# A change to a kernel

A Trainium2 kernel in raw Bass. Each change is traced through the code before it is run; then its result is given, and at the end why.

## The inputs

From the reference program:

~~~python
kernel_name = 'mk_cond_resid_d4_seqx_r4_0da226'
~~~

The reference program's inputs, by name, type and shape:

~~~text
x: float32 [2, 1024, 256]
cond_64: float32 [2, 64]
fside_16xSxS_0: float32 [16, 1024, 1024]
mask_BxS_bf1: bool [2, 1024]
mask_BxS_bk0: bool [2, 1024]
L0_cond_g_norm: float32 [256]
L0_cond_Wq: float32 [256, 1024]
L0_cond_Wkv: float32 [256, 128]
L0_cond_q_scale: float32 [64]
L0_cond_k_scale: float32 [64]
L0_cond_null_attn_bias: float32 [16]
L0_cond_w0: float32 [1, 256]
L0_cond_b0: float32 [256]
L0_cond_g0: float32 [256]
L0_cond_w1: float32 [256, 256]
L0_cond_b1: float32 [256]
L0_cond_g1: float32 [256]
L0_cond_w2: float32 [256, 16]
L0_cond_b2: float32 [16]
L0_cond_Wout: float32 [1024, 256]
L0_cond_g_out: float32 [256]
L1_cond_g_in: float32 [256]
L1_cond_null_attn_bias: float32 [16]
L1_cond_Wq: float32 [256, 1024]
L1_cond_Wkv: float32 [256, 128]
L1_cond_Wo: float32 [1024, 256]
L1_cond_g_out: float32 [256]
L2_cond_wt: float32 [8, 256]
L2_cond_wg: float32 [8, 64]
L2_cond_w_gate: float32 [8, 256, 128]
L2_cond_w_up: float32 [8, 256, 128]
L2_cond_w_down: float32 [8, 128, 256]
L2_cond_sw_gate: float32 [256, 256]
L2_cond_sw_up: float32 [256, 256]
L2_cond_sw_down: float32 [256, 256]
L3_cond_wt: float32 [8, 256]
L3_cond_wg: float32 [8, 64]
L3_cond_w_gate: float32 [8, 256, 128]
L3_cond_w_up: float32 [8, 256, 128]
L3_cond_w_down: float32 [8, 128, 256]
L3_cond_sw_gate: float32 [256, 256]
L3_cond_sw_up: float32 [256, 256]
L3_cond_sw_down: float32 [256, 256]
~~~

## The kernel

This version passes the check below. Parts that the changes do not touch are left out, as marked.

~~~python
import concourse.bass as bass
from concourse import mybir
from contextlib import ExitStack
F32 = mybir.dt.float32
F16 = mybir.dt.float16
I32 = mybir.dt.int32
U8 = mybir.dt.uint8
ALU = mybir.AluOpType
ACT = mybir.ActivationFunctionType
AX = mybir.AxisListType.X
P = 128
B, S, D = 2, 1024, 256
H, DH = 16, 64
INNER = H * DH
TILES = S // P
KC = D // P
HU = 4
HG = H // HU
UNITS = HG * B
STEPS = 2 * TILES
UW = HU * DH
E, M = 8, 128
SM = 256
G = 64
CHUNK = 4
TURNED = 2
CHUNKS = B * TILES // CHUNK
EB = E + SM // M
WS = 256.0
BIG = 60000.0
NEG = -1.0e30
EPS = 1e-5
TAB = S + P
class Plan:
    def __init__(self):
        self.steps = STEPS * UNITS * HU
        self.groups = []
        self.first_group = []
        for n in range(self.steps):
            self.first_group.append(len(self.groups))
            nk = self.tile(n) + 1 - (TURNED if self.turned(n) else 0)
            first = nk if nk <= 2 else (nk + 1) // 2
            self.groups.append((n, 0, first))
            if first < nk:
                self.groups.append((n, first, nk - first))
        self.first_group.append(len(self.groups))
        self.turn_count = [0]
        for n in range(self.steps):
            self.turn_count.append(self.turn_count[-1] + self.turned(n))
    def tile(self, n):
        return (n // (UNITS * HU)) % TILES
    def by_turns(self, n):
        return self.layer(n) == 1 and self.tile(n) >= TILES // 2
    def turned(self, n):
        return 0 <= n < self.steps and n % HU < HU - 1 and self.by_turns(n)
    def turns(self, n):
        return self.turn_count[n + 1]
    def layer(self, n):
        return n // (UNITS * HU * TILES)
    def unit(self, n):
        return n // HU
    def of(self, n):
        return range(self.first_group[n], self.first_group[n + 1])
    def at(self, n):
        return list(self.of(n)) if 0 <= n < self.steps else []
    def groups_done(self, n):
        return self.first_group[n + 1]
def model(nc, a, out):
    plan = Plan()
    N = plan.steps
    ctx = ExitStack()
    with ctx:
        def sb(name, shape, dt=F32):
            return ctx.enter_context(nc.sbuf_tensor(name, shape, dt))
        def pb(name, shape):
            return ctx.enter_context(nc.psum_tensor(name, shape, F32))
        def sem(name):
            return ctx.enter_context(nc.semaphore(name))
        table = nc.dram_tensor("rel_table", (H, TAB), F32).ap()
        x = sb("x", [P, B * TILES, D])
        bias = sb("bias", [P, 2, HU, S])
        moe_w = sb("moe_w", [P, 7680])
        wq = [sb(f"wq{i}", [P, 2, KC, INNER], F16) for i in range(2)]
        wkv = [sb(f"wkv{i}", [P, 2, KC, 2 * DH], F16) for i in range(2)]
        wo = [sb(f"wo{i}", [P, 2, INNER // P, D], F16) for i in range(2)]
        stage = sb("stage", [P, 2, 2048])
        k_a = [sb(f"k_a{i}", [P, B, S], F16) for i in range(2)]
        k_b = [sb(f"k_b{i}", [P, B, S], F16) for i in range(2)]
        v_s = [sb(f"v_s{i}", [P, B * TILES, 2, DH], F16) for i in range(2)]
        q_a = sb("q_a", [P, 2, HU * P], F16)
        q_b = sb("q_b", [P, 2, HU * P], F16)
        q_f = sb("q_f", [P, 2, UW])
        q_n = q_f[:, 0:1, :]
        q_16 = sb("q_16", [P, 2, HU, 2, DH], F16)
        q_sq = q_f[:, 1, :].rearrange("p (h d) -> p h d", h=HU)
        q_ss = sb("q_ss", [P, HU])
        q_r2 = sb("q_r", [P, 2, HU])
        xt = sb("xt", [P, 2, 2, B, KC, P], F16)
        xn = sb("xn", [P, B, D])
        st6 = sb("st6", [P, B, 6])
        mv = sb("mv", [P, B, 2])
        rstd = sb("rstd", [P, B])
        k_d = sb("k_d", [P, B, 2 * DH])
        k_sq = sb("k_sq", [P, B, DH])
        k_ss = sb("k_ss", [P, B])
        k_r = sb("k_r", [P, B])
        biased = sb("biased", [P, 2, S])
        probs = sb("probs", [P, 2, S])
        p_hi = sb("p_hi", [P, 4, 4 * P], F16)
        p_lo = sb("p_lo", [P, 4, 4 * P], F16)
        p_16 = q_f[:, :, :].rearrange("p a n -> p (a n)").bitcast(F16)\
            .rearrange("p (a h n) -> p a h n", a=2, h=2)
        p_t = sb("p_t", [P, 2, 2 * TURNED, P], F16)
        neg_null = sb("neg_null", [P, 4, HU])
        neg_max = sb("neg_max", [P, 2, HU])
        rows = sb("rows", [P, 2, HU])
        d_null = sb("d_null", [P, HU])
        p_null = sb("p_null", [P, HU])
        denom = sb("denom", [P, HU])
        r_den = sb("r_den", [P, HU])
        o_null = sb("o_null", [P, HU, DH])
        o_raw = sb("o_raw", [P, HU, DH])
        o_n = sb("o_n", [P, HU, DH])
        o_16 = sb("o_16", [P, 2, UW], F16)
        ot = sb("ot", [P, 2, UW // P, P], F16)
        ident16 = sb("ident16", [P, P], F16)
        y_acc = sb("y_acc", [P, B, D])
        y_st = sb("y_st", [P, 6])
        y_mv = sb("y_mv", [P, 2])
        y_rs = sb("y_rs", [P, 1])
        y_s = sb("y_s", [P, D])
        ident = sb("ident", [P, P])
        mhalf = sb("mhalf", [P, 16])
        k_scale = sb("k_scale", [P, DH])
        q_scale = sb("q_scale", [P, DH])
        null_b = [sb(f"null_b{i}", [P, H]) for i in range(2)]
        null_k = sb("null_k", [P, DH])
        null_kd = o_raw[:, 3, :]
        w_nk = [sb(f"w_nk{i}", [P, 2, KC, H], F16) for i in range(2)]
        w_nkf = sb("w_nkf", [P, KC, H])
        null_p = moe_w[:, 1536:1536 + INNER]
        null_t = sb("null_t", [P, 2, B, H])
        null_v = sb("null_v", [P, DH])
# ... lines 144 to 148 left out
        mask8 = probs[:, 0, :].bitcast(U8).rearrange("p (l n) -> p l n", l=2)
        ones64 = moe_w[0:G, 6240:6368]
        w1_sb = moe_w[:, 2560:3072].rearrange("p (k n) -> p k n", k=KC)
        w2_sb = moe_w[:, 3072:3104].rearrange("p (k n) -> p k n", k=KC)
        b2_sb = sb("b2_sb", [H, 1])
        rel_i = sb("rel_i", [P, TILES], I32)
# ... lines 155 to 163 left out
        g_rows = o_raw[0:3 * KC, 0:2, :].rearrange("p h d -> p (h d)")
        rh = moe_w[:, 0:512].rearrange("p (k n) -> p k n", k=2)
        re = moe_w[:, 512:1024].rearrange("p (k n) -> p k n", k=2)
        rht = moe_w[:, 1024:1536].rearrange("p (c k n) -> p c k n", c=KC, k=2)
        rvec = moe_w[:, 3104:4128].rearrange("p (v n) -> p v n", v=4)
        junk = moe_w[:, 4128:4384]
        turned_re = re.rearrange("p c n -> p (c n)").rearrange("p (c n) -> p c n", c=KC)
        tab = moe_w[0:H, 4384:4384 + TAB]
        xr = moe_w[:, 7168:7680].bitcast(F16).rearrange("p (a b c n) -> p a b c n", a=2, b=B, c=KC)
        wt_n = moe_w[0:E, 5536:6048].rearrange("p (l n) -> p l n", l=2)
        wg_n = moe_w[0:E, 6048:6176].rearrange("p (l n) -> p l n", l=2)
        cond_n = moe_w[0:B, 6176:6240]
        wt_s = sb("wt_s", [P, 2, 2, KC, E], F16)
        wt_f = sb("wt_f", [P, 2, KC, E])
        wg_t = sb("wg_t", [G, 2, E])
        cond_t = sb("cond_t", [G, B])
        cond_b = moe_w[0:G, 6368:6624].rearrange("p (b n) -> p b n", b=B)
        lg_half = sb("lg_half", [P, 2, B, E])
        place = sb("place", [P, E])
        mx_hi, mx_lo = (t_[:, :, :].rearrange("p a (k n) -> p a k n", k=KC) for t_ in (k_a[0], k_b[0]))
        gates = o_null[:, :, :].rearrange("p h d -> p (h d)").rearrange("p (i t e) -> p i t e", t=CHUNK, e=E)
        gl = [gates[:, i] for i in range(6)]
# ... lines 186 to 190 left out
        h_hi, h_lo = p_hi, p_lo
        moe_h = [moe_w[:, :].bitcast(F16),
                 bias[:, :, :, :].rearrange("p a h n -> p (a h n)")[:, 0:7680].bitcast(F16)]
        def moe_view(layer, hl, off, n):
            base = 2 * off_base[off]
            size = off_size[off]
            return moe_h[layer][:, base + hl * size: base + hl * size + n]
# ... lines 198 to 206 left out
        def halves_first(u):
            return u // UNITS % TILES >= TILES // 2
        def queries_by_dma(u):
            return u >= 0
        def query_turns(u):
            return sum(queries_by_dma(i) for i in range(u + 1))
        def pair_turns(u):
            return sum(queries_by_dma(i) for i in range(u % 2, u + 1, 2))
        def by_dma(u):
            return u // UNITS >= TILES + TILES // 2
        def dma_turns(u):
            return sum(by_dma(i) for i in range(u + 1))
        def pe_turns(u):
            return u + 1 - dma_turns(u)
        def halves_last(u):
            return sum(not halves_first(i) for i in range(u))
        def outputs_read(eng, u):
            if by_dma(u):
                eng.wait_ge(s_turn, 16 * dma_turns(u))
            else:
                eng.wait_ge(s["ot"], pe_turns(u))
        def heads(t, e):
            return t.rearrange("p (c e q) -> p e c q", e=2, q=P)[:, e]
        def null_of(u):
            if u < NU // 2:
                return neg_null[:, u % 4, :]
            T, at_ = divmod(u, UNITS)
            return null_t[:, T % 2, at_ % B, at_ // B * HU:(at_ // B + 1) * HU]
        def free_banks(n):
            return 0 <= n < N - 4 and all(plan.tile(i) < TILES // 2 for i in range(n + 1, n + 4))
        def banks(n):
            if free_banks(n):
                return sc[1][:, 512:1024] if n % HU == 0 else aux, sc[n % 2][:, 512:1024]
            return aux, tp[0] if n < 0 else aux
        def sems(part, names):
            return {name: sem(part + "_" + name) for name in names.split()}
        setup = sems("setup", """mhalf ident ident16 rel place ones penalty big nss nrinv
                    mt gt cb lg lgh half vec var root u tanh h pt t mm mid stats rstd n tanh2 h2
# ... lines 245 to 258 left out
        s_queries = [sem(f"queries_turned{i}") for i in range(2)]
        s_split = sem("probs_split")
        s_probs = [sem(f"probs_turned{i}") for i in range(2)]
        s_pv_turned = sem("pv_turned")
        s_bias = [sem(f"bias_in{i}") for i in range(2)]
        s_stage = [sem(f"stage_in{i}") for i in range(2)]
        s_in = {name: sem("in_" + name) for name in ("x", "x1", "rel", "gain", "w1", "w2", "head", "late", "mask", "moe")}
        def bcast(ap, n):
            return bass.AP(ap.tensor, ap.offset, [[0, P], [1, n]])
        def turned(t):
            dims = [list(d) for d in t.ap]
            step_, n_ = dims[-1]
            dims[-1] = [-step_, n_]
            return bass.AP(t.tensor, t.offset + (n_ - 1) * step_, dims)
        def flat(t):
            names_ = {3: "p a b -> p (a b)", 4: "p a b c -> p (a b c)"}
            return t.rearrange(names_[len(t.shape)]) if len(t.shape) > 2 else t
# ... lines 276 to 285 left out
            def ends(name):
                return moe_view(i, 0, name, sizes[name]), moe_view(i, 1, name, sizes[name])
# ... lines 288 to 298 left out
        PIECE = 256
        pieces = []
        job_end = []
        for jn, (_, ends_, gain, per) in enumerate(jobs):
            for hi, lo, at, size in ends_:
# ... lines 304 to 307 left out
                for c in starts:
                    w = min(step, size - c)
                    pieces.append((jn, hi[:, c:c + w], lo[:, c:c + w], at + c, w, gain,
                                   (at + c) // per if gain is not None else 0))
            job_end.append(len(pieces))
        stage_value = []
        so_far = [0, 0]
# ... lines 315 to 317 left out
        def kv_acts(T):
            return 5 * min(T + 1, TILES) + 3 * max(0, T + 1 - TILES)
        def load_at(jn):
            return 4 * (jn - 3) + 1 + (TILES * HG // 2 if jn >= 6 else 0)
        def y_adds(u):
            T, at_ = divmod(u, UNITS)
            return T * (UNITS - B) + max(0, at_ - B + 1)
        def load_job(eng, jn):
            if jn >= 2:
                eng.wait_ge(job_done, job_end[jn - 2])
            if jn in (3, 6):
                eng.wait_ge(s["wnk"], jn // 3)
            for src, at_, (c, n_) in jobs[jn][0]:
                eng.dma_start(stage[:, jn % 2, at_:at_ + c * n_].rearrange("p (c n) -> p c n", c=c),
                              src).then_inc(s_stage[jn % 2], 16)
        def turn_outputs(eng, u):
            if not by_dma(u):
                return
            eng.wait_ge(s["o_n"], u + 1)
            eng.wait_ge(s["y"], u)
            eng.dma_start_transpose(ot[:, :, :, :].rearrange("p h c q -> p (h c) q"),
                                    o_16[:, :, :].rearrange("p h n -> p (h n)")).then_inc(s_turn, 16)
        def turn_queries(eng, u):
            if not (u < NU and queries_by_dma(u)):
                return
            eng.wait_ge(s["q_low"], query_turns(u))
            if u >= 2:
                eng.wait_ge(s["scores"], HU * (u - 1))
            eng.dma_start_transpose(q_a[:, u % 2, :].rearrange("p (h q) -> p h q", q=P),
                                    q_16[:, u % 2, :, :, :].rearrange("p h e d -> p (h e d)")).then_inc(s_queries[u % 2], 16)
        def turn_probs(eng, n):
            if not plan.turned(n):
                return
            c = plan.turns(n) - 1
            eng.wait_ge(s_split, c + 1)
            if c >= 2:
                eng.wait_ge(s_pv_turned, c - 1)
            eng.dma_start_transpose(p_t[:, c % 2, :, :],
                                    p_16[:, c % 2, :, :].rearrange("p h n -> p (h n)")).then_inc(s_probs[c % 2], 16)
        def write_table(eng, r):
            c0 = (TILES - 2 - 2 * r) * P
            w = 2 * P if r else TAB - c0
            if r == 0:
                eng.wait_ge(setup["pad"], 1)
            eng.wait_ge(setup["tab"], r + 1)
            eng.dma_start(table[:, c0:c0 + w], tab[:, c0:c0 + w]).then_inc(table_in, 16)
        def load_bias(eng, g):
            step, hg = g // HG, g % HG
            layer, t = step // TILES, step % TILES
            w = P * (t + 1)
            if g >= 2:
                eng.wait_ge(s["biased"], UNITS // HG * HU * (g - 1))
            if layer == 0:
                if g % (2 * HG) == 0:
                    eng.wait_ge(table_in, 16 * (g // (2 * HG) + 1))
                src = bass.AP(table.tensor, hg * HU * TAB + (TILES - 1 - t) * P, [[1, P], [TAB, HU], [1, w]])
            else:
                src = a["fside_16xSxS_0"][hg * HU:(hg + 1) * HU, t * P:(t + 1) * P, 0:w]\
                    .rearrange("h p j -> p h j")
            eng.dma_start(bias[:, g % 2, :, 0:w], src).then_inc(s_bias[g % 2], 16)
        HEAD_LOADS = 5
        LATE_LOADS = 3
        NU = N // HU
        U0 = NU // 2
        STEP_N = UNITS * HU
        FIRST, LAST = -20, N + 8
        LINE, ACTIVE, TURN, MIX, SCALE, TURN2, OUT = range(7)
        ROUND = {0: (LINE, 0), 1: (LINE, 1), 6: (ACTIVE, 0), 7: (TURN, 0), 8: (MIX, 0), 11: (MIX, 1),
                 14: (SCALE, 0), 19: (TURN2, 0), 20: (OUT, 0)}
        TANH_AT, ROOT_AT = 2, 12
        IDLE_TURNS = {-7: 4, -5: 8, -4: 2, -3: 2, -2: 2, -1: 2}
        def in_round(n):
            r, at_ = n // STEP_N + 1, n % STEP_N
            return (r, *ROUND[at_]) if 1 <= r <= 3 and at_ in ROUND else (0, None, 0)
        def round_at(n, at_):
            return n // STEP_N + 1 if n % STEP_N == at_ and 0 <= n < 3 * STEP_N else 0
        def first_banks(cn):
            return (sc[0][:, 0:512], sc[0][:, 512:1024]) if cn == 0 else (op[:, :], aux[:, :])
        def logit_bank(cn):
            return sc[1][:, 0:CHUNK * E] if cn == 0 else aux[:, 0:CHUNK * E]
        def gate_step(en, cn):
            return en - (EB * (cn - 1) + (3 if cn == 1 else 1)) if 1 <= cn < 2 * CHUNKS else -1
# ... lines 400 to 476 left out
        def _(pool):
            gp = nc.gpsimd
            chain = [0]
            def link(ins):
                chain[0] += 1
                ins.then_inc(pool_chain, 1)
                pool.wait_ge(pool_chain, chain[0])
# ... lines 484 to 497 left out
            def rel_root():
                pool.wait_ge(setup["var"], 1)
                for c0, c1 in ((TILES - 2, TILES), (0, TILES - 2)):
                    gp.tensor_tensor(rel_rs[:, c0:c1], rel_v[:, c0:c1], mhalf[:, c0:c1], ALU.pow)\
                        .then_inc(setup["root"], 1)
            def row_rstd(r):
                pool.wait_ge(setup["stats"], r + 1)
                link(gp.tensor_scalar(r_rs[:, :], r_mv[:, :, 1], EPS, 0.0, ALU.add, ALU.add))
                gp.tensor_tensor(r_rs[:, :], r_rs[:, :], mhalf[:, 0:2], ALU.pow).then_inc(setup["rstd"], 1)
            def low_half(n):
                jn, hi, lo, at_, w, gain, gc = pieces[n]
                pool.wait_ge(setup["half"], (2, 4 if at_ % INNER < UW else 6, 7 + at_ // 1024)[jn])
                gp.tensor_tensor(lo, stage[:, jn % 2, at_:at_ + w], hi, ALU.subtract).then_inc(job_done, 1)
            def piece(n):
                jn, hi, lo, at_, w, gain, gc = pieces[n]
                pool.wait_ge(s_stage[jn % 2], stage_value[jn])
                src = stage[:, jn % 2, at_:at_ + w]
                if gain is None:
                    link(gp.tensor_scalar(src, src, WS, 1.0, ALU.mult, ALU.mult))
                else:
                    link(gp.tensor_scalar(src, src, g_in[gain][:, gc:gc + 1], WS, ALU.mult, ALU.mult))
                link(gp.tensor_copy(hi, src))
                gp.tensor_tensor(lo, src, hi, ALU.subtract).then_inc(job_done, 1)
            split = [0]
            def split_to(n):
                while split[0] < n:
                    piece(split[0])
                    split[0] += 1
            def lo_of(en):
                pool.wait_ge(f["h_hi"], en + 1)
                gp.tensor_tensor(h_lo[:, en % 4, :], h_f[:, en % 2, :], h_hi[:, en % 4, :], ALU.subtract)\
                    .then_inc(f["h_lo"], 1)
            def query_copy(u):
                if queries_by_dma(u):
                    pool.wait_ge(s_queries[u % 2], 16 * pair_turns(u))
                    gp.tensor_copy(q_b[0:DH, u % 2, :], q_a[0:DH, u % 2, :]).then_inc(s["q_dup"], 1)
                else:
                    pool.wait_ge(s["q_hi"], 2 * (u + 1))
                    gp.tensor_copy(q_a[0:DH, u % 2, :], q_b[0:DH, u % 2, :]).then_inc(s["q_dup"], 1)
                pool.wait_ge(s["q_dup"], u + 1)
            def split_probs(n):
                if not plan.turned(n):
                    return
                c = plan.turns(n) - 1
                w = P * (plan.tile(n) + 1)
                p_f = probs[:, n % 2, w - TURNED * P:w]
                pool.wait_ge(s["probs"], n + 1)
                if c >= 2:
                    pool.wait_ge(s_probs[c % 2], 16 * (c // 2))
                link(gp.tensor_copy(p_16[:, c % 2, 0, :], p_f))
                gp.tensor_tensor(p_16[:, c % 2, 1, :], p_f, p_16[:, c % 2, 0, :], ALU.subtract).then_inc(s_split, 1)
            def low_to(n):
                while split[0] < n:
                    low_half(split[0])
                    split[0] += 1
            pool.wait_ge(setup["mhalf"], 1)
            for n in range(FIRST, LAST):
                m, k = divmod(n, HU)
                if n == -15:
                    rel_root()
                    low_to(job_end[0])
                if n == -13:
                    pool.wait_ge(s_in["head"], 16 * HEAD_LOADS)
                    pool.wait_ge(s_in["mask"], 2 * 16)
                    pool.wait_ge(job_done, split[0])
                    pool.wait_ge(setup["root"], 2)
                    for i in range(2):
                        gp.tensor_scalar(k_b[i][DH:P, :, :].rearrange("p b n -> p (b n)"), mask8[DH:P, i, :],
                                         -1.0, BIG, ALU.add, ALU.mult).then_inc(setup["penalty"], 1)
                    pool.wait_ge(setup["penalty"], 2)
                if n == -12:
                    pool.wait_ge(setup["nss"], 1)
                    link(gp.tensor_tensor(null_r[:, :], null_r[:, :], mhalf[:, 0:1], ALU.pow))
                    gp.tensor_scalar(null_r[:, :], null_r[:, :], 1e12, 1.0, ALU.min, ALU.mult)\
                        .then_inc(setup["nrinv"], 1)
                    low_to(job_end[0] + KC)
                    row_rstd(0)
                if round_at(n, ROOT_AT):
                    row_rstd(round_at(n, ROOT_AT))
                split_probs(n)
                if k == 1 and 1 <= m <= NU:
# ... lines 579 to 585 left out
                    if halves_first(u):
                        link(last)
                        o_f = o_n[:, :, :].rearrange("p h d -> p (h d)")
                        link(gp.tensor_copy(o_16[:, 0, :], o_f))
                        last = gp.tensor_tensor(o_16[:, 1, :], o_f, o_16[:, 0, :], ALU.subtract)
                    last.then_inc(s["o_n"], 1)
                if k == 2 and 0 <= m + 3 < U0:
# ... lines 593 to 609 left out
                if k == 3 and -2 <= m < 0:
                    pool.wait_ge(s["q_nd"], m + 4)
                    pool.wait_ge(job_done, split[0])
                    query_copy(m + 2)
                if k == 3 and 0 <= m < NU:
                    u = m
                    pool.wait_ge(s["probs"], HU * (u + 1))
                    gp.tensor_tensor(d_null[:, :], neg_max[:, u % 2, :], null_of(u), ALU.subtract)\
                        .then_inc(s["d_null"], 1)
                    if m + 2 < NU:
# ... lines 620 to 630 left out
                if k == 3 and 0 <= m + 2 < U0:
# ... lines 632 to 635 left out
                    link(gp.tensor_tensor(null_of(u), null_t[:, T % 2, at_ % B, hs], q_r2[:, u % 2, :], ALU.mult))
                    gp.tensor_tensor(null_of(u), null_of(u), null_b[0][:, hs], ALU.subtract).then_inc(s["null"], 1)
                for T in range(STEPS):
                    n0 = T * STEP_N
# ... lines 640 to 660 left out
                if n == N + 6:
                    lo_of(1)
                for p_ in range(STEPS * B):
                    T, bt = divmod(p_, B)
                    mu = T * UNITS + (HG - 1) * B + bt
                    if n == HU * (mu + 2) + 1:
                        pool.wait_ge(s["y_st"], p_ + 1)
                        link(gp.tensor_scalar(y_rs[:, :], y_mv[:, 1:2], EPS, 0.0, ALU.add, ALU.add))
                        gp.tensor_tensor(y_rs[:, :], y_rs[:, :], mhalf[:, 0:1], ALU.pow).then_inc(s["y_rs"], 1)
                    if n == HU * (mu + 2) + 3:
                        pool.wait_ge(s["y_n"], p_ + 1)
                        if p_ == 0:
                            pool.wait_ge(s_in["late"], 16 * LATE_LOADS)
                        y_t = y_acc[:, bt, :]
                        link(gp.tensor_tensor(y_t, y_t, g_out[T // TILES][:, :], ALU.mult))
                        x_t = x[:, bt * TILES + T % TILES, :]
                        gp.tensor_tensor(x_t, x_t, y_t, ALU.add).then_inc(s["x_new"], 1)
                if n == -9:
                    low_to(job_end[1])
                if n >= -7 and split[0] < job_end[2]:
                    low_to(split[0] + 1)
                if k == 1 and job_end[2] <= split[0] < job_end[9]\
                        and n >= max(2 * STEP_N, 2 * HU * load_at(pieces[split[0]][0])):
                    if split[0] == job_end[2]:
                        pool.wait_ge(setup["vec"], 1)
                    if split[0] == job_end[5]:
                        pool.wait_ge(table_in, 4 * 16)
                        pool.wait_ge(s["wnk"], 2)
                        pool.wait_ge(setup["lgh"], 1)
                    if split[0] == job_end[8]:
                        pool.wait_ge(s["q_proj"], U0)
                    split_to(split[0] + 1)
            split_to(job_end[9])
            pool.wait_ge(s["biased"], N)
            for en in range(2, 2 * CHUNKS * EB):
                if split[0] < len(pieces):
                    split_to(split[0] + 1)
                lo_of(en)
        @block.scalar
        def _(act):
            ac = nc.scalar
            for i, v in enumerate(("w0", "b0", "g0", "b1")):
                act.dma_start(rvec[:, i, :], bcast(a["L0_cond_" + v], D)).then_inc(s_in["rel"], 16)
            for i, v in enumerate(("L0_cond_g_norm", "L0_cond_g1", "L1_cond_g_in")):
                act.dma_start(g_rows[i * KC:(i + 1) * KC, :], a[v].rearrange("(k p) -> k p", p=P))\
                    .then_inc(s_in["gain"], 16)
            act.dma_start(null_k[:, :], bcast(a["cond_64"][0, :], DH)).then_inc(s_in["head"], 16)
            act.dma_start(k_scale[:, :], bcast(a["L0_cond_k_scale"], DH)).then_inc(s_in["head"], 16)
            act.dma_start(q_scale[:, :], bcast(a["L0_cond_q_scale"], DH)).then_inc(s_in["head"], 16)
            act.dma_start(null_b[0][:, :], bcast(a["L0_cond_null_attn_bias"], H)).then_inc(s_in["head"], 16)
            act.dma_start(null_v[:, :], bcast(a["cond_64"][1, :], DH)).then_inc(s_in["head"], 16)
            def table_tanh(r):
                act.wait_ge(setup["root"], 1 if r == 0 else 2)
                act.wait_ge(setup["u"], 2 * r + 2)
                for i in range(2):
                    k_ = TILES - 2 - 2 * r + i
                    ac.activation(re[:, i, :], rh[:, i, :], ACT.Tanh, scale=rel_rs[:, k_:k_ + 1])\
                        .then_inc(setup["tanh"], 1)
            def table_turned(r, bank):
                act.wait_ge(setup["pt"], 2 * r + 1)
                ac.activation(rht.rearrange("p c k n -> p (c k n)"), bank, ACT.Copy).then_inc(setup["t"], 1)
            def table_tanh2(r, bank):
                if r == 0:
                    act.wait_ge(setup["vec"], 2)
                act.wait_ge(setup["pt"], 2 * r + 2)
                for kc in range(KC):
                    ac.activation(turned_re[:, kc, :], bank[:, kc * 2 * P:(kc + 1) * 2 * P], ACT.Tanh,
                                  scale=g1_c[:, kc:kc + 1]).then_inc(setup["tanh2"], 1)
            halves = [0]
            def weight_half(jn, kc, per, c0, c1):
                act.wait_ge(s_stage[jn % 2], stage_value[jn])
                src = stage[:, jn % 2, kc * per + c0:kc * per + c1]
                dst = (wkv if jn == 0 else wq)[0][:, 0, kc, c0:c1]
                ac.activation(src, src, ACT.Copy, scale=g_ws[:, kc:kc + 1]).then_inc(act_chain, 1)
                halves[0] += 1
                act.wait_ge(act_chain, halves[0])
                ac.activation(dst, src, ACT.Copy).then_inc(setup["half"], 1)
            def out_half(c):
                act.wait_ge(s_stage[0], stage_value[2])
                src = stage[:, 0, c * 1024:(c + 1) * 1024]
                ac.activation(src, src, ACT.Copy, scale=WS).then_inc(act_chain, 1)
                halves[0] += 1
                act.wait_ge(act_chain, halves[0])
                ac.activation(flat(wo[0][:, 0])[:, c * 1024:(c + 1) * 1024], src, ACT.Copy).then_inc(setup["half"], 1)
# ... lines 745 to 747 left out
            def x_hi(cn):
                for kc, bank in enumerate(first_banks(cn)):
                    act.wait_ge(f["xt"], KC * cn + kc + 1)
                    if cn >= 2 and kc == 0:
                        act.wait_ge(f["gu"], EB * (cn - 1))
                    ac.activation(mx_hi[:, cn % 2, kc, :], bank, ACT.Copy).then_inc(f["xt_hi"], 1)
            def gate_exp(cn):
                act.wait_ge(f["shifted"], cn + 1)
                ac.activation(gl[1][:, :, :], gl[0][:, :, :], ACT.Exp).then_inc(f["exp"], 1)
            def tenth(en):
                act.wait_ge(f["gu"], en + 1)
                if en >= 1:
                    act.wait_ge(f["leaky"], en)
                ac.activation(g_t, sc[en % 2][:, 0:512], ACT.Copy, scale=0.01 / WS).then_inc(f["tenth"], 1)
            def half(en):
                act.wait_ge(f["h"], en + 1)
                if en >= 4:
                    act.wait_ge(f["down"], 2 * (en - 3))
                ac.activation(h_hi[:, en % 4, :], h_f[:, en % 2, :], ACT.Copy).then_inc(f["h_hi"], 1)
            for n in range(FIRST, LAST):
# ... lines 768 to 784 left out
                if 0 <= i < N:
                    w = P * (plan.tile(i) + 1)
# ... lines 787 to 792 left out
                    if plan.turned(i - 2):
                        act.wait_ge(s_split, plan.turns(i - 2))
                    if i % HU == 0 and u >= 2:
                        act.wait_ge(s["denom"], u - 1)
# ... lines 797 to 846 left out
                def small():
# ... lines 848 to 883 left out
                    if k == 2 and 0 <= m - 1 < NU and not by_dma(m - 1):
                        u = m - 1
                        act.wait_ge(s["ot"], pe_turns(u))
                        if halves_first(u):
                            o_t = second.bitcast(F16)[:, 0:2 * UW].rearrange("p (c q) -> p c q", q=P)
                            ac.activation(ot[:, :, :, :].rearrange("p h c q -> p (h c) q"),
                                          turned(o_t) if u < U0 else o_t, ACT.Copy).then_inc(s["ot_in"], 1)
# ... lines 891 to 938 left out
        def _(dve):
            ve = nc.vector
            chain = [0]
            def link(ins):
                chain[0] += 1
                ins.then_inc(dve_chain, 1)
                dve.wait_ge(dve_chain, chain[0])
            def table_vectors():
# ... lines 947 to 954 left out
                for i in range(2):
                    last = ve.tensor_scalar(rvec[:, i, :], rvec[:, i, :], r_mv[:, i, 0:1], 0.5, ALU.subtract, ALU.mult)
                link(last)
                link(ve.tensor_tensor_reduce(out=junk, in0=rvec[:, 0, :], in1=rvec[:, 1, :], scale=8.0 / D, scalar=0.0,
# ... lines 959 to 965 left out
            def table_line(r, i):
                if r > 0 and i == 0:
                    dve.wait_ge(setup["pt"], 2 * r)
                k_ = TILES - 2 - 2 * r + i
                ve.scalar_tensor_tensor(rh[:, i, :], rvec[:, 0, :], rel_f[:, k_:k_ + 1], rvec[:, 1, :],
                                        ALU.mult, ALU.add).then_inc(setup["u"], 1)
            def table_active(r):
                dve.wait_ge(setup["tanh"], 2 * r + 2)
                ve.scalar_tensor_tensor(rh, re, 1.0, rh, ALU.add, ALU.mult).then_inc(setup["h"], 1)
# ... lines 975 to 987 left out
            def table_scale(r):
                dve.wait_ge(setup["rstd"], r + 1)
                for i in range(2):
                    last = ve.tensor_scalar(rh[:, i, :], rh[:, i, :], r_mv[:, i, 0:1], r_rs[:, i:i + 1],
                                            ALU.subtract, ALU.mult)
                last.then_inc(setup["n"], 1)
            def table_active2(r, bank):
                dve.wait_ge(setup["tanh2"], 2 * r + 2)
                ve.scalar_tensor_tensor(rht.rearrange("p c k n -> p (c k n)"), re.rearrange("p k n -> p (k n)"), 1.0,
                                        bank, ALU.add, ALU.mult).then_inc(setup["h2"], 1)
            def table_gains():
                dve.wait_ge(s_in["w2"], 2 * 16)
                dve.wait_ge(setup["vec"], 1)
                for kc in range(KC):
                    last = ve.tensor_scalar(w2_sb[:, kc, :], w2_sb[:, kc, :], g1_c[:, kc:kc + 1], None, ALU.mult)
                last.then_inc(setup["vec"], 1)
            def row_gains(src):
                dve.wait_ge(setup["gt"], 1)
                ve.tensor_scalar(g_ws[:, :], src[:, 0:KC], WS, None, ALU.mult)
                ve.tensor_scalar(g1_c[:, :], src[:, KC:2 * KC], 0.5, None, ALU.mult)
                ve.tensor_copy(g_in[1][:, :], src[:, 2 * KC:3 * KC]).then_inc(setup["vec"], 1)
            def table_out(r, src):
                dve.wait_ge(setup["mm"], 3 * r + 3)
                c0 = (TILES - 2 - 2 * r) * P
                ve.tensor_scalar(tab[:, c0:c0 + 2 * P], src, b2_sb[:, 0:1], None, ALU.add).then_inc(setup["tab"], 1)
            def x_lo(cn, kc):
                bank = first_banks(cn)[kc]
                dve.wait_ge(f["xt_hi"], KC * cn + kc + 1)
                ve.tensor_tensor(mx_lo[:, cn % 2, kc, :], bank, mx_hi[:, cn % 2, kc, :], ALU.subtract)\
                    .then_inc(f["xt_lo"], 1)
            def over_e(t_):
                return t_[:, :].unsqueeze(2).to_broadcast([P, CHUNK, E])
            def gate_shift(cn):
                layer, ch = divmod(cn, CHUNKS)
                bt = ch * CHUNK // TILES
                if cn == 0:
                    dve.wait_ge(s["o_raw"], NU)
                dve.wait_ge(f["logit"], cn + 1)
                link(ve.scalar_tensor_tensor(gl[2][:, :, :], logit_bank(cn).rearrange("p (t e) -> p t e", t=CHUNK),
                                             0.5 / WS, lg_half[:, layer, bt, :].unsqueeze(1).to_broadcast([P, CHUNK, E]),
                                             ALU.mult, ALU.add))
                link(ve.reduce_max(gm[0][:, :], gl[2][:, :, :], AX))
                ve.tensor_tensor(gl[0][:, :, :], gl[2][:, :, :], over_e(gm[0]), ALU.subtract).then_inc(f["shifted"], 1)
            def gate_scores(cn):
                dve.wait_ge(f["exp"], cn + 1)
                link(ve.reduce_sum(gm[0][:, :], gl[1][:, :, :], AX))
                link(ve.reciprocal(gm[1][:, :], gm[0][:, :]))
                link(ve.tensor_tensor(gl[2][:, :, :], gl[1][:, :, :], over_e(gm[1]), ALU.mult))
            def gate_first(r):
                left = gl[2] if r == 0 else gl[4]
                link(ve.reduce_max(gm[2 + r][:, :], left[:, :, :], AX))
                link(ve.tensor_tensor(gl[3][:, :, :], left[:, :, :], over_e(gm[2 + r]), ALU.is_equal))
                link(ve.tensor_tensor(gl[3][:, :, :], gl[3][:, :, :],
                                      place[:, :].unsqueeze(1).to_broadcast([P, CHUNK, E]), ALU.mult))
            def gate_drop(r):
                left = gl[2] if r == 0 else gl[4]
                link(ve.reduce_max(gm[4][:, :], gl[3][:, :, :], AX))
                link(ve.tensor_tensor(gl[3][:, :, :], gl[3][:, :, :], over_e(gm[4]), ALU.is_equal))
                link(ve.scalar_tensor_tensor(gl[4 + r][:, :, :], gl[3][:, :, :], -4.0, left[:, :, :],
                                             ALU.mult, ALU.add))
            def gate_weights(cn):
                link(ve.scalar_tensor_tensor(gm[4][:, :], gm[2][:, :], 1e-20, gm[3][:, :], ALU.add, ALU.add))
                link(ve.reciprocal(gm[5][:, :], gm[4][:, :]))
                link(ve.tensor_scalar(gl[3][:, :, :], gl[5][:, :, :], 0.0, 1.0 / WS, ALU.is_lt, ALU.mult))
                link(ve.tensor_tensor(gl[3][:, :, :], gl[3][:, :, :], gl[2][:, :, :], ALU.mult))
                ve.tensor_tensor(comb[:, cn % 2, :, :], gl[3][:, :, :], over_e(gm[5]), ALU.mult).then_inc(f["comb"], 1)
# ... lines 1054 to 1067 left out
            def leaky(en):
                dve.wait_ge(f["tenth"], en + 1)
                ve.scalar_tensor_tensor(g_l, sc[en % 2][:, 0:512], 1.0 / WS, g_t, ALU.mult, ALU.max)\
                    .then_inc(f["leaky"], 1)
            def product(en):
                dve.wait_ge(f["leaky"], en + 1)
                if en >= 2:
                    dve.wait_ge(f["h_lo"], en - 1)
                ve.scalar_tensor_tensor(h_f[:, en % 2, :], sc[en % 2][:, 512:1024], 1.0 / WS, g_l,
                                        ALU.mult, ALU.mult).then_inc(f["h"], 1)
            def null_columns(l):
                link(ve.tensor_copy(w_nk[l][:, 0, :, :], w_nkf[:, :, :]))
                ve.tensor_tensor(w_nk[l][:, 1, :, :], w_nkf[:, :, :], w_nk[l][:, 0, :, :], ALU.subtract)\
                    .then_inc(s["wnk"], 1)
            def null_product(kc):
                dve.wait_ge(setup["half"], 5 + kc)
                if kc == 0:
                    dve.wait_ge(setup["nrinv"], 1)
                    link(ve.scalar_tensor_tensor(null_kd[:, :], null_k[:, :], null_r[:, 0:1], k_scale[:, :],
                                                 ALU.mult, ALU.mult))
                src = stage[:, 1, kc * INNER:(kc + 1) * INNER].rearrange("p (h d) -> p h d", h=H)
                prod = null_p.rearrange("p (h d) -> p h d", h=H)
                link(ve.tensor_tensor(prod, src, null_kd[:, :].unsqueeze(1).to_broadcast([P, H, DH]), ALU.mult))
            def null_sum(kc):
                prod = null_p.rearrange("p (h d) -> p h d", h=H)
                link(ve.reduce_sum(w_nkf[:, kc, :], prod, AX))
            def null_norm():
                dve.wait_ge(s_in["head"], 16 * HEAD_LOADS)
                ve.tensor_tensor_reduce(out=null_sq[:, :], in0=null_k[:, :], in1=null_k[:, :], scale=1.0, scalar=0.0,
                                        op0=ALU.mult, op1=ALU.add, accum_out=null_r[:, :]).then_inc(setup["nss"], 1)
                link(ve.scalar_tensor_tensor(k_scale[:, :], k_scale[:, :], 8.0, q_scale[:, :], ALU.mult, ALU.mult))
            def null_step(j):
# ... lines 1100 to 1103 left out
                elif part == 0:
                    if p_ == 0:
                        dve.wait_ge(job_done, job_end[4])
                    src = stage[:, 0, p_ * UW:(p_ + 1) * UW].rearrange("p (h d) -> p h d", h=HU)
                    link(ve.tensor_tensor(prod, src, null_k[:, :].unsqueeze(1).to_broadcast([P, HU, DH]), ALU.mult))
# ... lines 1109 to 1111 left out
            def gate_prep(src):
                dve.wait_ge(setup["mt"], 1)
                link(ve.tensor_scalar(wt_f[:, :, :, :].rearrange("p l k e -> p (l k e)"), src[:, 0:32], WS, None, ALU.mult))
                for l in range(2):
                    link(ve.tensor_copy(wt_s[:, l, 0, :, :], wt_f[:, l, :, :]))
                    ve.tensor_tensor(wt_s[:, l, 1, :, :], wt_f[:, l, :, :], wt_s[:, l, 0, :, :], ALU.subtract)
                ve.tensor_copy(wg_t[:, :, :].rearrange("p l e -> p (l e)"), src[0:G, 32:48])
                link(ve.tensor_copy(cond_t[:, :], src[0:G, 48:50]))
                dve.wait_ge(setup["ones"], 1)
                for b in range(B):
                    last = ve.tensor_scalar(cond_b[:, b, :], ones64[:, :], cond_t[:, b:b + 1], None, ALU.mult)
                last.then_inc(setup["cb"], 1)
            def gate_const(src):
                dve.wait_ge(setup["lg"], 1)
                ve.tensor_scalar(lg_half[:, :, :, :].rearrange("p l b e -> p (l b e)"), src[:, 64:96], 0.5, None, ALU.mult)\
                    .then_inc(setup["lgh"], 1)
            ve.memset(tab[:, S:TAB], NEG).then_inc(setup["pad"], 1)
            gate_prep(op)
            for n in range(FIRST, LAST):
# ... lines 1131 to 1150 left out
                if k == 1 and 1 <= m <= NU:
# ... lines 1152 to 1154 left out
                    if plan.by_turns(HU * u):
                        dve.wait_ge(s_pv_turned, plan.turns(HU * u + 2))
                    ve.tensor_tensor(o_raw[:, :, :], op[:, 0:UW].rearrange("p (h d) -> p h d", h=HU),
                                     o_null[:, :, :], ALU.add).then_inc(s["o_raw"], 1)
# ... lines 1159 to 1161 left out
                if 0 <= i < N:
                    w = P * (plan.tile(i) + 1)
# ... lines 1164 to 1213 left out
                if k == 0 and 0 <= m + 2 < U0:
                    u = m + 2
                    dve.wait_ge(s["q_high"], query_turns(u))
                    ve.tensor_tensor(q_16[:, u % 2, :, 1, :], q_n[:, 0, :].rearrange("p (h d) -> p h d", h=HU),
                                     q_16[:, u % 2, :, 0, :], ALU.subtract).then_inc(s["q_low"], 1)
                if k == 3 and 0 <= m + 2 < NU and not queries_by_dma(m + 2):
                    u = m + 2
                    dve.wait_ge(s["q_hi"], 2 * (u + 1))
                    for e in range(2):
                        ve.tensor_tensor(heads(q_a[DH:P, u % 2, :], e),
                                         first[e * DH:(e + 1) * DH, 0:UW].rearrange("p (c q) -> p c q", q=P),
                                         heads(q_b[0:DH, u % 2, :], e), ALU.subtract).then_inc(s["q_lo"], 1)
                def small():
                    for T in range(STEPS):
# ... lines 1228 to 1247 left out
                        if n == n0 - 7:
                            dve.wait_ge(s["k_hi"], T + 1)
                            cols = slice(t * P, (t + 1) * P)
                            ve.tensor_tensor(k_b[layer][0:DH, :, cols],
                                             second[0:DH, 0:B * P].rearrange("p (b n) -> p b n", b=B),
                                             k_a[layer][0:DH, :, cols], ALU.subtract).then_inc(s["k_lo"], 1)
                            nl_ps = second[:, B * P:B * P + B * H].rearrange("p (b h) -> p b h", b=B)
                            if layer == 0:
# ... lines 1256 to 1259 left out
                            else:
# ... lines 1261 to 1263 left out
                                ve.scalar_tensor_tensor(null_t[:, T % 2, :, :], nl_ps, -DH ** -0.5 / WS,
                                                        null_b[1][:, :].unsqueeze(1).to_broadcast([P, B, H]),
                                                        ALU.mult, ALU.subtract).then_inc(s["null_t"], 1)
                    if k == 2 and 0 <= m - 1 < NU and not halves_first(m - 1):
                        u = m - 1
# ... lines 1269 to 1280 left out
                for j in range(max(1, len(now))):
                    if j < len(now):
# ... lines 1283 to 1285 left out
                        ve.tensor_tensor(p_lo[:, gi % 4, 0:nb * P], tp[gi % 2][:, 0:nb * P],
                                         p_hi[:, gi % 4, 0:nb * P], ALU.subtract).then_inc(s["p_lo"], 1)
                    if j == 0:
                        small()
# ... lines 1290 to 1334 left out
                for p_ in range(STEPS * B):
# ... lines 1336 to 1341 left out
                    if n == HU * (mu + 2) + 2:
                        dve.wait_ge(s["y_rs"], p_ + 1)
                        ve.tensor_scalar(y_acc[:, bt, :], y_acc[:, bt, :], y_mv[:, 0:1], y_rs[:, 0:1],
                                         ALU.subtract, ALU.mult).then_inc(s["y_n"], 1)
            for en in range(2, 2 * CHUNKS * EB + 2):
                if en < 2 * CHUNKS * EB:
# ... lines 1348 to 1371 left out
        def _(pe):
            te = nc.tensor
            def three(out_, l_hi, l_lo, r_hi, r_lo, first, last):
                te.matmul(out_, l_hi, r_hi, start=first, stop=False)
                te.matmul(out_, l_hi, r_lo, start=False, stop=False)
                return te.matmul(out_, l_lo, r_hi, start=False, stop=last)
            def table_turn(r, half_, bank):
                pe.wait_ge(setup["n" if half_ else "h"], r + 1)
                for kc in range(KC):
                    for i_ in range(2):
                        at_ = (kc * 2 + i_) * P
                        last = te.transpose(bank[:, at_:at_ + P], rh[:, i_, kc * P:(kc + 1) * P], ident[:, :])
                last.then_inc(setup["pt"], 1)
            def table_mix(r, i_, o_):
                pe.wait_ge(setup["t"], r + 1)
                if r == 0:
                    pe.wait_ge(s_in["w1"], 16)
                for kc in range(KC):
                    last = te.matmul(o_, rht[:, kc, i_, :], w1_sb[:, kc, :], start=(kc == 0), stop=(kc == KC - 1))
                last.then_inc(setup["mm"], 1)
            def table_out(r, o_):
                pe.wait_ge(setup["h2"], r + 1)
                if r == 0:
                    pe.wait_ge(setup["vec"], 2)
                for kc in range(KC):
                    last = te.matmul(o_, w2_sb[:, kc, :], rht[:, kc, :, :].rearrange("p k n -> p (k n)"),
                                     start=(kc == 0), stop=(kc == KC - 1))
                last.then_inc(setup["mm"], 1)
            def gate_turn(bank):
                pe.wait_ge(s_in["moe"], 5 * 16)
                for l in range(2):
                    for kc in range(KC):
                        at_ = (l * KC + kc) * E
                        te.transpose(bank[:, at_:at_ + E], wt_n[:, l, kc * P:(kc + 1) * P], ident[0:E, 0:E])
                    te.transpose(bank[0:G, 32 + l * E:32 + (l + 1) * E], wg_n[:, l, :], ident[0:E, 0:E])
                te.transpose(bank[0:G, 48:50], cond_n, ident[0:B, 0:B]).then_inc(setup["mt"], 1)
            def gains_turn(bank):
                pe.wait_ge(s_in["gain"], 3 * 16)
                te.transpose(bank[:, 0:3 * KC], g_rows[:, :], ident[0:3 * KC, 0:3 * KC]).then_inc(setup["gt"], 1)
            def gate_lin(bank):
                pe.wait_ge(setup["cb"], 1)
                for l in range(2):
                    for b in range(B):
                        at_ = 64 + (l * B + b) * E
                        last = te.matmul(bank[:, at_:at_ + E], cond_b[:, b, :], wg_t[:, l, :], start=True, stop=True)
                last.then_inc(setup["lg"], 1)
            pe.wait_ge(setup["ident"], 1)
            free = {0: [], 1: [], 2: [], 3: []}
            def release(b_):
                for sem_, value in free[b_]:
                    pe.wait_ge(sem_, value)
            def take(second_, *after):
                b_ = 2
                if free_banks(slot_n) and (second_ or slot_n % HU == 0):
                    b_ = slot_n % 2 if second_ else 1
                if slot_n < 0 and second_:
                    b_ = 3
                release(b_)
                free[b_] = after
            def pv(gi):
# ... lines 1432 to 1434 left out
                nk = plan.tile(n) + 1
# ... lines 1436 to 1452 left out
            def pv_turned(n):
# ... lines 1454 to 1457 left out
                nk = plan.tile(n) + 1
                c = plan.turns(n) - 1
                pe.wait_ge(s_probs[c % 2], 16 * (c // 2 + 1))
                for jj in range(TURNED):
                    j = nk - TURNED + jj
# ... lines 1463 to 1487 left out
            def logits(cn):
                layer = cn // CHUNKS
                pe.wait_ge(f["xt_lo"], KC * (cn + 1))
                if cn == 0:
                    pe.wait_ge(s["biased"], N)
                for i_ in range(CHUNK):
                    cols = slice(i_ * P, (i_ + 1) * P)
                    for kc in range(KC):
                        last = three(logit_bank(cn)[:, i_ * E:(i_ + 1) * E], mx_hi[:, cn % 2, kc, cols], mx_lo[:, cn % 2, kc, cols],
                                     wt_s[:, layer, 0, kc, :], wt_s[:, layer, 1, kc, :], kc == 0, kc == KC - 1)
                last.then_inc(f["logit"], 1)
            def gate_up(en):
# ... lines 1500 to 1505 left out
                if cn % CHUNKS == 0:
                    pe.wait_ge(job_done, job_end[9 + 4 * layer] if e >= E else job_end[7 + 4 * layer])
                for name, at_ in (("gate", 0), ("up", 512)):
                    for kc in range(KC):
# ... lines 1510 to 1518 left out
            def down(en):
# ... lines 1520 to 1522 left out
                if cn % CHUNKS == 0:
                    pe.wait_ge(job_done, job_end[9 + 4 * layer] if e >= E else job_end[8 + 4 * layer])
                name, c0 = ("down", e * D) if e < E else ("sdown", (e - E) * D)
                size = 2048 if e < E else 512
# ... lines 1527 to 1535 left out
            def idle_turns(count, bank):
                for _ in range(count):
                    te.transpose(bank[:, 0:P], ident[:, :], ident[:, :])
# ... lines 1539 to 1541 left out
            for n in range(FIRST, LAST):
# ... lines 1543 to 1554 left out
                if 0 <= i < N:
                    layer, t, u = plan.layer(i), plan.tile(i), plan.unit(i)
# ... lines 1557 to 1581 left out
                if k == 0 and 0 <= m - 2 < NU:
# ... lines 1583 to 1589 left out
                    if u % U0 == 0:
                        pe.wait_ge(job_done, job_end[3 * layer + 2])
                    for cc in range(UW // P):
                        rows_ = hg * (UW // P) + cc
# ... lines 1594 to 1606 left out
                if k == 1 and 0 <= m + 3 < NU:
# ... lines 1608 to 1614 left out
                    if hg == 0:
# ... lines 1616 to 1618 left out
                        if T == TILES:
                            pe.wait_ge(job_done, job_end[4])
                    if T == 0 and bt == 0:
                        pe.wait_ge(job_done, job_end[0] + KC * (hg + 1))
                    for kc in range(KC):
                        cols = slice(hg * UW, (hg + 1) * UW)
# ... lines 1625 to 1629 left out
                def small():
                    for T in range(STEPS):
# ... lines 1632 to 1641 left out
                        if n == n0 - 11:
                            take(True, (s["kv_v"], T + 1))
                            pe.wait_ge(s["xt_lo"], T + 1)
                            if t == 0:
                                pe.wait_ge(job_done, job_end[3 * layer])
                            for bt in range(B):
                                for kc in range(KC):
# ... lines 1649 to 1741 left out
def kernel(**inputs):
# ... lines 1743 to 1747 left out
    for name, value in inputs.items():
# ... lines 1749 to 1752 left out
        aps[name] = nc.dram_tensor("in_" + name, v.shape, mybir.dt.from_np(v.dtype), kind="ExternalInput").ap()
    out = nc.dram_tensor("out", (B, S, D), F32, kind="ExternalOutput").ap()
# ... lines 1755 to 1757 left out
~~~

## The check

Each version is built for the chip and then run in the instruction-level simulator with its race detector on. The run must end, and the outputs must be finite and agree with the reference within bounds. A version can fail by a data race, a semaphore race, a deadlock, NaN or inf, wrong values, a read of memory that it has not written, or a refusal by the build. The simulator fills memory that was never written with NaN and refuses most reads of bytes that still belong to an earlier tile.

## Change 1, to the kernel above

~~~diff
--- before.py
+++ after.py
@@ -50,7 +50,7 @@
     def tile(self, n):
         return (n // (UNITS * HU)) % TILES
     def by_turns(self, n):
-        return self.layer(n) == 1 and self.tile(n) >= TILES // 2
+        return self.tile(n) >= TILES // 2
     def turned(self, n):
         return 0 <= n < self.steps and n % HU < HU - 1 and self.by_turns(n)
     def turns(self, n):
@@ -108,8 +108,8 @@
         probs = sb("probs", [P, 2, S])
         p_hi = sb("p_hi", [P, 4, 4 * P], F16)
         p_lo = sb("p_lo", [P, 4, 4 * P], F16)
-        p_16 = q_f[:, :, :].rearrange("p a n -> p (a n)").bitcast(F16)\
-            .rearrange("p (a h n) -> p a h n", a=2, h=2)
+        p_16 = [t_.bitcast(F16).rearrange("p (a h n) -> p a h n", a=2, h=2)
+                for t_ in (moe_w[:, 0:512], q_f[:, :, :].rearrange("p a n -> p (a n)"))]
         p_t = sb("p_t", [P, 2, 2 * TURNED, P], F16)
         neg_null = sb("neg_null", [P, 4, HU])
         neg_max = sb("neg_max", [P, 2, HU])
@@ -353,7 +353,7 @@
             if c >= 2:
                 eng.wait_ge(s_pv_turned, c - 1)
             eng.dma_start_transpose(p_t[:, c % 2, :, :],
-                                    p_16[:, c % 2, :, :].rearrange("p h n -> p (h n)")).then_inc(s_probs[c % 2], 16)
+                                    p_16[plan.layer(n)][:, c % 2, :, :].rearrange("p h n -> p (h n)")).then_inc(s_probs[c % 2], 16)
         def write_table(eng, r):
             c0 = (TILES - 2 - 2 * r) * P
             w = 2 * P if r else TAB - c0
@@ -544,8 +544,8 @@
                 pool.wait_ge(s["probs"], n + 1)
                 if c >= 2:
                     pool.wait_ge(s_probs[c % 2], 16 * (c // 2))
-                link(gp.tensor_copy(p_16[:, c % 2, 0, :], p_f))
-                gp.tensor_tensor(p_16[:, c % 2, 1, :], p_f, p_16[:, c % 2, 0, :], ALU.subtract).then_inc(s_split, 1)
+                link(gp.tensor_copy(p_16[plan.layer(n)][:, c % 2, 0, :], p_f))
+                gp.tensor_tensor(p_16[plan.layer(n)][:, c % 2, 1, :], p_f, p_16[plan.layer(n)][:, c % 2, 0, :], ALU.subtract).then_inc(s_split, 1)
             def low_to(n):
                 while split[0] < n:
                     low_half(split[0])
@@ -685,6 +685,8 @@
                         pool.wait_ge(setup["vec"], 1)
                     if split[0] == job_end[5]:
                         pool.wait_ge(table_in, 4 * 16)
+                        for i in range(2):
+                            pool.wait_ge(s_probs[i], 16 * (plan.turns(N // 2 - 1) // 2))
                         pool.wait_ge(s["wnk"], 2)
                         pool.wait_ge(setup["lgh"], 1)
                     if split[0] == job_end[8]:
~~~

### Trace

1. The diff, hunk by hunk.
 - `by_turns`: drops the `layer(n) == 1` term, so layer 0 tiles 4 to 7 become turned steps too. This touches `turn_count`, `groups`, and the counts on `s_split`, `s_probs` and `s_pv_turned`.
 - `p_16`: becomes a list. Layer 0 uses `moe_w[:, 0:512]` as F16, layer 1 uses `q_f` as before.
 - `turn_probs`: the DMA source becomes `p_16[plan.layer(n)]`.
 - `split_probs`: both Pool writes go to `p_16[plan.layer(n)]`.
 - Pool piece loop: at `split[0] == job_end[5]`, two new waits on `s_probs[i]` for `16 * (plan.turns(N // 2 - 1) // 2)`.

2. Constants. HG = 4, UNITS = 8, STEPS = 16, STEP_N = 32, so N = 16 * 8 * 4 = 512. Layer 0 is n = 0..255. Tile 4 begins at n = 128. Turned steps in layer 0 are n = 128..255 with n % 4 < 3, which is 128 * 3 / 4 = 96. Layer 1 adds another 96, for c from 96 to 191. Since 96 is even, the parity of `c % 2` runs on cleanly into layer 1.

3. Shape of the new `p_16`. 512 fp32 columns give 1024 F16 elements, and a=2, h=2, n=256 multiplies to 1024. `p_f` is 2 * 128 = 256 wide. The shapes agree, and Pool and DMA both work in SBUF here.

4. Does the layer 0 `p_16` meet live data in `moe_w[:, 0:512]`? `rh` is `moe_w[:, 0:512]`. It is used by the table rounds, and `in_round` admits only r = 1..3, so n runs to 64 + 20 = 84 at most; TURN2, the last reader of `rh`, sits at n = 83. The first `split_probs` write is at n = 128 and follows `pool.wait_ge(s["probs"], n + 1)`, i.e. 129. Scores for step 128 come from PE after its transposes of round 3, and the Trainium skill states that matmuls start and complete in program order. The probabilities depend on those scores, so the old `rh` is finished with. `null_p` starts at 1536, `rht` at 1024, and `re` covers 512 to 1024; none of these overlap.

5. Reuse of the two `p_16` slots. For c >= 2 Pool waits `s_probs[c % 2] >= 16 * (c // 2)`. For c = 2 that is 16, the finished transpose of c = 0; for c = 95 it is 752, that of c = 93. Each increment belongs to one slot's semaphore, so the count is not filled by the other slot's DMA. The `p_t` side waits `s_pv_turned >= c - 1`. The body of `pv_turned` is partly left out; its printed wait `16 * (c // 2 + 1)` fits.

6. Next, the MoE weights that later land in `moe_w`. `moe_h[0]` is `moe_w` itself, so the pieces of job 6 onwards would overwrite the layer 0 `p_16`. The new wait is meant to hold them until the layer 0 transposes finish. Its value: `plan.turns(255)` = `turn_count[256]` = 96, 96 // 2 = 48, 16 * 48 = 768 on each of the two semaphores.

7. At which n does Pool execute that wait? The gate is `k == 1`, `job_end[2] <= split[0] < job_end[9]`, and `n >= max(2 * STEP_N, 2 * HU * load_at(...))`. At `split[0] == job_end[5]` the next piece is of job 6, and `load_at(6)` = 4 * 3 + 1 + 8 * 4 // 2 = 29, giving n >= 8 * 29 = 232. The first k == 1 step from there is n = 233.

8. Is `split[0]` already at `job_end[5]` by n = 233? Lines choosing `step` and `starts` are left out. Job 3 holds KC * 128 = 256 columns per partition, job 4 2 * 1024 = 2048, job 5 8 * 256 = 2048. With PIECE 256, and 128 for a gain block of 128, that is about 2 + 8 + 8 = 18 pieces. The line `job_end[0] + KC * (hg + 1)` agrees with 8 pieces for the query job. `load_at(3..5)` = 1, 5, 9 give 8, 40, 72, all close to 64. One piece every four steps from n = 65 ends near n = 133. To push the job 6 entry past n = 254 would need some 48 pieces, almost three times as many. So the wait falls at n = 233.

9. What can `s_probs` reach while Pool stands at n = 233? In each iteration `split_probs(n)` runs before the piece code, so splits are done for turned n <= 233. From 128 to 231 there are 26 groups of four, 78 turned steps; n = 232 and 233 add two, making 80. That is 40 per parity, so each `s_probs` can reach at most 640. The wait asks for 768.

10. Could another source supply the missing 128? `s_probs` is incremented in `turn_probs`, which waits `s_split >= c + 1`. `s_split` is incremented by the last instruction of `split_probs` on Pool. For c = 80 the wait is `s_split >= 81`, and step 234's split lies after the blocked wait in Pool's own stream. Pool instructions issue in program order and a wait holds the following ones, so Pool waits for transposes which wait for Pool. The loop closes with no way out on any schedule.

11. The remainder, briefly. ACT waits `s_split >= plan.turns(i - 2)` before overwriting a `probs` slot, so ACT stalls a couple of steps later, and DVE and PE follow. The `o_raw` wait on `plan.turns(HU * u + 2)` counts that unit's three turned heads correctly for layer 0 too. The parts of `small` and `pv_turned` left out cannot add to `s_split` ahead of Pool's loop.

12. Weighing. The layer 0 buffer is free of `rh` by n = 128 and its slot reuse is ordered. The added wait, however, demands all 96 layer 0 transposes at n = 233, when only 80 splits have been issued by the very engine that waits. The forecast is a hang of the run at that point, certain rather than schedule-dependent.

Verdict before the run: it deadlocks (chance of passing: 4 in 100).

### Result

The version deadlocked.

~~~text
DeadlockException: Deadlock detected!
simulate(): machine quiescent with 7 timeline(s) still parked — deadlock:
  Core 0: SP waits for PL, PL waits for SP.
  Core 0: SP is stuck at I-576 (EventSemaphore, just before kernel.py:355): probs_split (Sem213) is 80 and must be >= 81. PL I-3949 (TensorTensor, kernel.py:548) would add 1, but comes 7 instructions after I-3938, where PL is stuck; 111 more instructions would add to it.
  Core 0: PL is stuck at I-3938 (EventSemaphore, just before kernel.py:516): probs_turned0 (Sem214) is 640 and must be >= 768. SP I-577 (DmaTransposeAnt, kernel.py:355) would add 16, but comes 1 instruction after I-576, where SP is stuck; 55 more instructions would add to it.
  Core 0: DVE is stuck at I-16735 (TensorTensor, kernel.py:1288): attn_p_hi (Sem138) is 406 and must be >= 407. ACT I-9924 (Activation, kernel.py:912) would add 1, but comes 3 instructions after I-9920, where ACT is stuck; 489 more instructions would add to it.
  Core 0: ACT is stuck at I-9920 (EventSemaphore, just before kernel.py:799): probs_split (Sem213) is 80 and must be >= 81. PL I-3949 (TensorTensor, kernel.py:548) would add 1, but comes 7 instructions after I-3938, where PL is stuck; 111 more instructions would add to it.
  Core 0: PE is stuck at I-29370 (EventSemaphore, just before kernel.py:1717): attn_p_lo (Sem139) is 406 and must be >= 407. DVE I-16735 (TensorTensor, kernel.py:1288) would add 1, but DVE is stuck at it; 489 more instructions would add to it.
~~~

## Trying a fix

Step 9 found it: with `probs_split` at 80, `probs_turned0` stops at 640, and Pool's wait for 768 precedes the 81st split. With the layer 0 `p_16` left where it is, the repair must move that wait, with job 6's first piece, past the last layer 0 split at n = 254; lowering 768 would expose unread halves.

~~~diff
--- before.py
+++ after.py
@@ -681,5 +681,5 @@
                     low_to(split[0] + 1)
                 if k == 1 and job_end[2] <= split[0] < job_end[9]\
-                        and n >= max(2 * STEP_N, 2 * HU * load_at(pieces[split[0]][0])):
+                        and n >= max(2 * STEP_N if split[0] < job_end[5] else N // 2, 2 * HU * load_at(pieces[split[0]][0])):
                     if split[0] == job_end[2]:
                         pool.wait_ge(setup["vec"], 1)
~~~

Job 6 now starts at n = 257. There `split_probs` has already waited for 768 on both semaphores, so the added waits need nothing later from Pool. The risk is the shift of 24 steps: with a likely 8 pieces, job 6 ends at n = 285, and the load of job 8, likely issued near n = 296, waits for it. A larger piece count or an earlier load could close another loop; a left-out reader of `moe_w` is the smaller risk. Chance of passing: 82 in 100.

The patched version passed the check.

The run confirms that the deadlock is gone and that no race or wrong value took its place; the patched version was not run on a chip. It cures the fault: job 6 opens at n = 257, where both awaited counts come from splits already issued. The reason given before the run was false in one point: by n = 257 `split_probs` has waited for no more than 752, at c = 94 and 95. It first waits for 768 at c = 96 and 97, which are n = 384 and 385. The added waits need nothing later from Pool because all 96 layer 0 splits stand ahead of them. The patch defers the job 6 pieces that stood between n = 233 and 256. Another place to mend is the layer 0 `p_16` address. The 8 pieces and the load near n = 296 rested on left-out lines.

## Why change 1 failed

A wait must not need, directly or through other engines, an instruction that comes later in the waiting engine's own stream, since the engine's later instructions cannot pass it. Before the change, `p_16` lay in `q_f` alone, so job 6 needed no wait on the transposes. The waits in `split_probs` reach back to the transpose of the same slot's previous use, whose split Pool had already issued.

A chip would hang too (not run): the Trainium skill says engines synchronise only through semaphores and names unsatisfiable waits as a cause of hangs.

The trace in hindsight. The forecast was right. Steps 7 and 9 decided it, and step 10 closes the loop. Step 8's remark that 8, 40 and 72 are all close to 64 is loose: 8 and 40 lie below the floor `2 * STEP_N` = 64, so jobs 3 and 4 can open no earlier than n = 65, and its estimate of about n = 133 is not changed by this. Step 8 rested on left-out lines for the piece count; the count of 80 at the stall settles that the wait fell where step 7 put it. Step 6 took job 6 to write the new buffer's bytes; no printed line shows the offsets, and the pass of the patched version does not test it. Step 11's stall of ACT, DVE and PE is confirmed.

To carry over. When a wait for a whole phase's completions is added to an engine that also issues the work behind them, count how much of that work precedes the wait in that engine's own stream, and compare it with the awaited value.
